# A change to a kernel

A Trainium2 kernel in raw Bass. Each change is traced through the code before it is run; then its result is given, and at the end why.

## The inputs

From the reference program:

~~~python
kernel_name = 'mk_adj_resnorm_d2_adj_r2_0e04cb'
~~~

The reference program's inputs, by name, type and shape:

~~~text
x: float32 [64, 128, 256]
adj: int32 [64, 128, 128]
L0_gnn_Wq: float32 [256, 256]
L0_gnn_Wk: float32 [256, 256]
L0_gnn_Wv: float32 [256, 256]
L0_gnn_Wo: float32 [256, 256]
L1_gnn_attn_w: float32 [3, 512]
L1_gnn_attn_b: float32 [3]
L1_gnn_W1: float32 [3, 256, 1024]
L1_gnn_b1: float32 [3, 1024]
L1_gnn_W2: float32 [3, 1024, 256]
L1_gnn_b2: float32 [3, 256]
L1_gnn_g1: float32 [3, 256]
L1_gnn_beta1: float32 [3, 256]
L1_gnn_g2: float32 [3, 256]
L1_gnn_beta2: float32 [3, 256]
~~~

## The kernel

This version passes the check below. Parts that the changes do not touch are left out, as marked.

~~~python
from contextlib import ExitStack
import concourse.bass as bass
from concourse import mybir
F32 = mybir.dt.float32
F32R = mybir.dt.float32r
I32 = mybir.dt.int32
ALU = mybir.AluOpType
ACT = mybir.ActivationFunctionType
P = 128
GROUP = 4
EPS = 1e-5
MASKED = -1e30
FFB = [0, 1, 2, 0, 1, 2, 0, 1]
START = 1
LOWEST = -3.0e38
def split_product(pe, out, w, x, w_of, x_of, ks=(0, 1)):
    terms = [(a, b, k) for k in ks for a, b in ((0, 0), (0, 1), (1, 0))]
    for n, (a, b, k) in enumerate(terms):
        last = pe.matmul(out, w_of(w[a], k), x_of(x[b], k), start=(n == 0 and k == 0),
                         stop=(n == len(terms) - 1 and k == 1))
    return last
def gnn_kernel(nc, x_in, adj, Wq, Wk, Wv, Wo, attn_w, attn_b, W1, b1, W2, b2, g1, beta1, g2, beta2, out):
    B, N, D = x_in.shape
    L, F = b1.shape
    NH = 8
    DK = D // NH
    KT = D // P
    FT = F // P
    NG = B // GROUP
    TOK = GROUP * N
    T = L * NG
    SCALE = 1.0 / float(DK) ** 0.5
    assert N == P and KT == 2 and TOK == 512 and FT == 8 and NG % 2 == 0
    hist = nc.dram_tensor("hist", [T + NG, GROUP, N, D], F32).ap()
    mask_hist = nc.dram_tensor("mask_hist", [NG, GROUP, N, N], F32).ap()
# ... lines 36 to 38 left out
    def layer_of(t):
        l = t >> (NG.bit_length() - 1)
        return l if isinstance(l, int) else nc.s_assert_within(
            l, 0, L - 1, skip_runtime_bounds_check_because="t is a step, below L * NG")
    def block_of(dram, t):
        return dram[bass.ds(t, 1)].rearrange("o j p d -> p (o j) d")
    with ExitStack() as whole:
        def tensor_maker(ctx, stage=""):
            return lambda name, shape, dt=F32: ctx.enter_context(nc.sbuf_tensor(stage + name, shape, dt))
        def sem_maker(ctx):
            return lambda *names: [ctx.enter_context(nc.semaphore(n)) for n in names]
        sb, sems = tensor_maker(whole), sem_maker(whole)
        ps = whole.enter_context(nc.psum_tensor("ps", [P, 8, 512], F32))
        ident = sb("ident", [P, P])
# ... lines 53 to 55 left out
        affine = sb("affine", [P, L, 5, D])
# ... lines 57 to 63 left out
        xo = [sb(f"xo{i}", [P, GROUP, D]) for i in range(2)]
        XW = D + 2
# ... lines 66 to 68 left out
        ab = [sb(f"ab{i}", [P, 1]) for i in range(2)]
        g_ld = sems("g_ld_even", "g_ld_odd")
        mask1_st = sems("mask1_st_even", "mask1_st_odd")
        mv_out, ln_chain, ln_out = sems("mv_out", "ln_chain", "ln_out")
        ident_set, const_ld, w_ld, aff_set, zeros_set = sems("ident_set", "const_ld", "w_ld", "aff_set", "zeros_set")
        stored = sems("stored_even", "stored_odd")
        def load_layer_weights(e, layer):
            e.dma_start(w1_raw[:], W1[bass.ds(layer, 1)].rearrange("o (k p) f -> p (o k) f", p=P)).then_inc(w_ld, 16)
            e.dma_start(w2_raw[:], W2[bass.ds(layer, 1)].rearrange("o (m p) d -> p (o m) d", p=P)).then_inc(w_ld, 16)
        def load_step(e, t, par, half):
            e.wait_ge(stored[par], START + 16 * (half + 1))
# ... lines 80 to 82 left out
            e.dma_start(aw[par][:].rearrange("p a d -> p (a d)"),
                        attn_w[bass.ds(l, 1), :].to_broadcast([P, 2 * D])).then_inc(g_ld[par], 16)
            e.dma_start(ab[par][:], attn_b[bass.ds(l, 1)].rearrange("(a o) -> a o", o=1).to_broadcast([P, 1])).then_inc(g_ld[par], 16)
        fence_dve = sb("fence_dve", [P, 192])
        holds = {"dve": 0, "pool": 0}
# ... lines 88 to 92 left out
        def hold_pool(e, sem, value):
            e.wait_ge(sem, value)
            n = holds["pool"] = holds["pool"] + 1
            e.tensor_tensor(fence_pool[:, n:n + 1], half_neg[:, 0:1], half_neg[:, 0:1], ALU.add)
        def layernorm_on_pool(e, chain, n0, stats, inv, y, dest, done=None):
            e.tensor_scalar(inv[:, 0, :], stats[:, :, 1], EPS, None, ALU.add).then_inc(chain, 1)
            e.tensor_scalar(inv[:, 1, :], stats[:, :, 0], -1.0, None, ALU.mult).then_inc(chain, 1)
            e.wait_ge(chain, n0 + 1)
            e.tensor_tensor(inv[:, 2, :], inv[:, 0, :], half_neg[:], ALU.pow).then_inc(chain, 1)
            e.wait_ge(chain, n0 + 3)
            e.tensor_tensor(inv[:, 3, :], inv[:, 1, :], inv[:, 2, :], ALU.mult).then_inc(chain, 1)
            hold_pool(e, chain, n0 + 4)
            for j in range(GROUP):
                last = e.tensor_scalar(dest[:, j, :], y[:, j, 0:D], inv[:, 2, j:j + 1], inv[:, 3, j:j + 1],
                                       ALU.mult, ALU.add)
            last.then_inc(chain if done is None else done, 1)
# ... lines 109 to 112 left out
        with ExitStack() as ctx:
# ... lines 114 to 148 left out
            S = ps[:, 0:4, 0:2 * N]
            A = [ps[:, 4, :], ps[:, 5, :]]
            PB = [ps[:, 6, :], ps[:, 7, :]]
            def steps(e, body, first=0):
                with e.Fori(first, NG // 2 - 1) as q:
                    for par in range(2):
                        body(q, par, True, True)
                body(NG // 2 - 1, 0, True, False)
                body(NG // 2 - 1, 1, False, False)
# ... lines 158 to 180 left out
                def body(q, par, more):
                    t = 2 * q + par
                    if more:
                        e.wait_ge(xT_made, 2 * (t + 2))
                        e.dma_start(xq[:], block_of(x_g, t + 2)).then_inc(xq_ld, 16)
                    e.wait_ge(masks_made, 2 * (t + 1))
                    e.dma_start(block_of(mask_hist, t), mask1[par][:]).then_inc(mask1_st[par], 16)
                    if more:
                        e.wait_ge(y_out, START + GROUP * (t + 1))
                        load(t + 2, par)
                    if not isinstance(t, int) or t < NG - 1:
                        e.wait_ge(ln_out, START + t + 1)
                        e.dma_start(block_of(hist, t), xo[par][:]).then_inc(stored[par], 16)
# ... lines 194 to 227 left out
                def body(q, par, a1, a2):
                    t = 2 * q + par
                    if a1:
                        e.wait_ge(masks_made, 2 * (t + 1))
                        e.wait_ge(peaked, GROUP * t + 1)
                        make_masks(q + (par + 1) // 2, 1 - par, t + 1)
                    if isinstance(t, int) and t == NG - 1:
                        return
                    e.wait_ge(stored[par], START + 16 * q)
                    ln_group(e, t, par)
# ... lines 238 to 343 left out
                def exps(i, b, half):
                    for h in range(4 - 4 * half, 8 - 4 * half):
                        ins = e.activation(probs[b][:, h, :], probs[b][:, h, :], ACT.Exp, bias=neg_peak[b][:, h:h + 1],
                                           scale=SCALE, accum_out=den[b][:, h:h + 1])
                    ins.then_inc(exped, 1)
                def body(q, par, a1, a2):
                    t = 2 * q + par
                    for j, i, has1, _ in graphs(q, par, a1):
                        if j > 0 and a1:
                            proj_copy(t + 1, 1 - par, 2 * (j - 1))
                            proj_copy(t + 1, 1 - par, 2 * (j - 1) + 1)
                        e.wait_ge(pT_made, 2 * i + 1)
                        e.copy(probsT[:, 4:8, :].rearrange("p h n -> p (h n)"), PB[1]).then_inc(pT_out_b, 1)
                        if j == 3 and a2:
                            for k in range(KT):
                                xT_hi(t + 2, k)
                        if has1 and j < 3:
                            e.wait_ge(peaked, i + 2)
                            exps(i + 1, (j + 1) % 2, 0)
                        e.wait_ge(rdenT_made, i + 1)
                        e.copy(rdenT[:], PB[1][:, 0:D].rearrange("p (k n) -> p k n", k=KT)).then_inc(rdenT_out, 1)
                        if has1:
                            if j == 3:
                                e.wait_ge(peaked, i + 2)
                                exps(i + 1, (j + 1) % 2, 0)
                            exps(i + 1, (j + 1) % 2, 1)
# ... lines 370 to 388 left out
            def _(e):
# ... lines 390 to 424 left out
                def body(q, par, a1, a2, before=True):
                    t = 2 * q + par
                    for j, i, _, (has2, t2, par2, j2) in graphs(q, par, a1):
                        e.wait_ge(exped, 2 * i + 2)
                        e.reciprocal(rden[:], den[j % 2][:]).then_inc(den_inv, 1)
                        e.wait_ge(den_inv, i + 1)
                        e.tensor_copy(rden_cols[:], rden[:].rearrange("p (h o) -> p h o", o=1)
                                      .to_broadcast([P, NH, DK])).then_inc(rden_out, 1)
                        e.wait_ge(pT_made, 2 * i + 2)
                        e.tensor_copy(probsT[:, 0:4, :].rearrange("p h n -> p (h n)"), PB[0]).then_inc(pT_out_a, 1)
                        if j == 0 and before:
                            statistics(i - 1, 1 - par, GROUP - 1)
                        if j == 3 and a2:
                            xT_lo(t + 2)
                        e.wait_ge(rdenT_out, START + i + 1)
                        e.wait_ge(pv_made, i + 1)
                        e.scalar_tensor_tensor(out=att[:].rearrange("p k n -> p (k n)"), in0=PB[0][:, 0:D], scalar=0.0,
                                               in1=rdenT[:].rearrange("p k n -> p (k n)"), op0=ALU.max, op1=ALU.mult).then_inc(att_out, 1)
                        e.wait_ge(att_out, i + 1)
                        e.tensor_copy(attT[0][:], att[:]).then_inc(attT_hi_out, 1)
                        e.wait_ge(attT_hi_out, i + 1)
                        e.tensor_tensor(attT[1][:], att[:], attT[0][:].bitcast(F32), ALU.subtract).then_inc(attT_lo_out, 1)
                        if j == 0 and before:
                            e.wait_ge(ln_out, START + t - 1)
                        if j == 0:
                            e.wait_ge(x_ld[par], 32 * (q + 1))
                        def residual(i=i, j=j):
                            e.wait_ge(wo_made, i + 1)
                            e.tensor_tensor(y[par][:, j, :], PB[0][:, 0:D], xl[par][:, j, :], ALU.add).then_inc(y_out, 1)
                        if has2:
                            masked_scores(i + 2, t2, par2, j2, residual, at=4 if j == GROUP - 1 else NH)
                        else:
                            residual()
                        if j < GROUP - 1:
                            statistics(i, par, j)
# ... lines 460 to 469 left out
        with ExitStack() as ctx:
            sb = tensor_maker(ctx, "gnn_")
            W = [sb("w1_hi", [P, KT, F], F32R), sb("w1_lo", [P, KT, F], F32R)]
            V = [sb("w2_hi", [P, FT, D], F32R), sb("w2_lo", [P, FT, D], F32R)]
            x, mask = gx, gmask
            warm = sb("warm", [P, 2])
            junk = sb("junk", [P, GROUP, 2, D])
            s_i = sb("s_i", [P, GROUP])
            s_j = sb("s_j", [P, GROUP])
            u = sb("u", [P, GROUP, N])
            top = sb("top", [P, GROUP])
            small = sb("small", [P, 5, GROUP])
            zeros = sb("zeros", [P, GROUP])
            e1 = sb("e1", [P, GROUP, N])
            e2 = sb("e2", [P, GROUP, N])
            pT = sb("pT", [P, GROUP, N])
            rden = sb("grden", [P, GROUP])
            y1 = sb("res1", [P, GROUP, D])
            y2 = sb("res2", [P, GROUP, D])
            norm = sb("norm", [P, GROUP, D])
            n1 = sb("n1", [P, GROUP, D])
# ... lines 491 to 509 left out
                    "recip_out", "y1_out", "bn1_out", "mv1_out", "ln1", "n1_out", "hb_out", "hT_made", "hT_hi_out",
                    "hT_lo_out", "ff2_made", "y2_out", "bn2_out", "mv2_out", "ln2", "norm2_out", "x_out")))
            FF1 = [ps[:, i, :] for i in range(3)]
            FF2 = [ps[:, 3, 0:D], ps[:, 4, 0:D]]
            AGG = [ps[:, 5, :], ps[:, 6, :]]
            TB = ps[:, 7, :]
            HT = [TB, AGG[0]]
            FIRST = (L - 1) * NG
            def steps(e, body, new_layer=lambda l: None, peel_layer_end=False, peel_last_layer=False):
                pairs = NG // 2
                with e.Fori(0, L - 1) as l:
                    new_layer(l)
                    with e.Fori(0, pairs - peel_layer_end) as p:
                        for par in range(2):
                            body(l * pairs + p, par, True, True, False, False)
                    if peel_layer_end:
                        for par in range(2):
                            body(l * pairs + (pairs - 1), par, True, True, par == 1, False)
                new_layer(L - 1)
                first = (L - 1) * pairs
                if peel_last_layer:
                    for par in range(2):
                        body(first, par, True, True, False, par == 1)
                with e.Fori(first + peel_last_layer, L * pairs - 1) as q:
                    for par in range(2):
                        body(q, par, True, True, False, peel_last_layer)
                body(L * pairs - 1, 0, True, False, False, True)
                body(L * pairs - 1, 1, False, False, False, True)
            def ahead(q, par, d):
                return 2 * q + (par + d), (par + d) % 2, q + (par + d) // 2
            block = ctx.enter_context(nc.Block())
            @block.sync
            def _(e):
# ... lines 543 to 549 left out
                def store_x(q, par):
                    t = 2 * q + par
                    e.wait_ge(x_out, t + 1)
                    e.dma_start(block_of(hist, t + NG), xo[par][:]).then_inc(stored[par], 16)
                def store_out(q, par):
                    t1, p1, h1 = ahead(q, par, -1)
# ... lines 556 to 560 left out
                e.wait_ge(ln_out, START + NG)
                e.dma_start(block_of(hist, NG - 1), xo[1][:]).then_inc(stored[1], 16)
                for t in range(2):
                    e.dma_start(fin[t][:], block_of(hist, t)).then_inc(fin_ld[t], 16)
# ... lines 565 to 589 left out
            def _(e):
# ... lines 591 to 595 left out
                e.sem_inc(fin_out, START)
                e.wait_ge(aff_set, 1)
                def row(l, n):
                    return affine[:, bass.ds(l, 1), n, :].to_broadcast([P, GROUP, D])
                def ln_attention(t1, par1):
                    l = layer_of(t1)
                    hold_pool(e, mv1_out, t1 + 1)
                    if not isinstance(t1, int):
                        hold_pool(e, hT_made, 2 * t1)
                    layernorm_on_pool(e, ln1, 5 * t1, mv1, inv, y1, n1, n1_out)
                    e.wait_ge(n1_out, t1 + 1)
                    e.tensor_tensor(hb[par1][:], n1[:], row(l, 0), ALU.mult).then_inc(ln1, 1)
                    e.wait_ge(ln1, 5 * t1 + 5)
                    e.tensor_tensor(hb[par1][:], hb[par1][:], row(l, 2), ALU.add).then_inc(hb_out, 1)
                    e.wait_ge(hb_out, t1 + 1)
                def ln_ffn(t, par, half, last_layer):
                    l = layer_of(t)
                    hold_pool(e, mv2_out, t + 1)
                    layernorm_on_pool(e, ln2, 5 * t, mv2, inv, y2, norm, norm2_out)
                    e.wait_ge(norm2_out, START + t + 1)
                    e.tensor_tensor(norm[:], norm[:], row(l, 3), ALU.mult).then_inc(ln2, 1)
                    e.wait_ge(ln2, 5 * t + 5)
                    e.wait_ge(stored[par], START + 16 * (T // 2 if last_layer else half + NG // 2))
                    e.tensor_tensor(xo[par][:], norm[:], row(l, 4), ALU.add).then_inc(x_out, 1)
                    e.wait_ge(x_out, t + 1)
                def final_norm(t1, par1):
                    hold_pool(e, mv3_out, t1 - FIRST + 1)
                    layernorm_on_pool(e, ln3, 4 * (t1 - FIRST), mv3, inv, fin[par1], fin[par1], fin_out)
                    e.wait_ge(fin_out, START + t1 - FIRST + 1)
                def body(q, par, a1, a2, layer_end, final):
                    if a1:
                        t1, p1, _ = ahead(q, par, 1)
                        ln_attention(t1, p1)
                    if final:
                        t1, p1, _ = ahead(q, par, -1)
                        final_norm(t1, p1)
                    ln_ffn(2 * q + par, par, q, final or isinstance(q, int))
# ... lines 633 to 636 left out
            def _(e):
                def probs_T(t1):
                    e.wait_ge(p_out, t1 + 1)
                    for j in range(GROUP):
                        mm = e.transpose(TB[:, j * N:(j + 1) * N], e1[:, j, :], ident[:])
                    mm.then_inc(pT_made, 1)
                def aggregate(t1, par1, j):
                    if j == 0:
                        e.wait_ge(pT_out, t1 + 1)
                    if j >= 2:
                        e.wait_ge(y1_out, GROUP * t1 + j - 1)
                    e.matmul(AGG[j % 2][:, 0:XW], pT[:, j, :], x[par1][:, j, :], start=True, stop=True).then_inc(agg_made, 1)
                def spread_sj(t2):
                    e.wait_ge(aij_out, t2 + 1)
                    for j in range(GROUP):
                        mm = e.transpose(TB[:, j * N:(j + 1) * N], s_j[:, j:j + 1].to_broadcast([P, N]), ident[:])
                    mm.then_inc(sjT_made, 1)
                def transpose_h(t1):
                    e.wait_ge(n1_out, t1 + 1)
                    for k in range(KT):
                        for j in range(GROUP):
                            mm = e.transpose(HT[k][:, j * N:(j + 1) * N], n1[:, j, k * P:(k + 1) * P], ident[:])
                        mm.then_inc(hT_made, 1)
                def ffn2(t, j, a2):
                    e.wait_ge(y2_out, START + GROUP * t + (j - 1 if j >= 2 else 0))
                    terms = [(m, a, b) for m in range(FT) for a, b in ((0, 0), (0, 1), (1, 0))]
                    for n, (m, a, b) in enumerate(terms):
                        if j == 1 and m == FT // 2 and (a, b) == (0, 0) and a2:
                            spread_sj(t + 2)
                        if j == 0 and (a, b) == (0, 0):
                            e.wait_ge(g_lo_out, FT * t + m + 1)
                        mm = e.matmul(FF2[j % 2], g[a][:, m, j * N:(j + 1) * N], V[b][:, m, :],
                                      start=(n == 0), stop=(n == len(terms) - 1))
                    mm.then_inc(ff2_made, 1)
                def body(q, par, a1, a2, layer_end, final):
                    t = 2 * q + par
                    t1, p1, _ = ahead(q, par, 1)
                    e.wait_ge(hT_hi_out, 2 * (t + 1))
                    e.wait_ge(hT_lo_out, 2 * (t + 1))
                    if a1:
                        probs_T(t1)
                    e.wait_ge(w_split, 2 * layer_of(t) + 1)
                    for m in range(FT):
                        if m >= 3:
                            e.wait_ge(g_lo_out, FT * t + m - 2)
                        split_product(e, FF1[FFB[m]], W, hT, lambda w, k: w[:, k, m * P:(m + 1) * P],
                                      lambda x_, k: x_[:, k, :]).then_inc(ff1_made, 1)
                        if a1:
                            for j in {0: (0, 1), 3: (2,), 4: (3,)}.get(m, ()):
                                aggregate(t1, p1, j)
                    e.wait_ge(w_split, 2 * layer_of(t) + 2)
                    for j in range(GROUP):
                        if j == 3 and a1:
                            if a2:
                                e.wait_ge(u_out, t + 3)
                            transpose_h(t1)
                        ffn2(t, j, a2)
                e.wait_ge(x_ones, 2)
                spread_sj(0)
                probs_T(0)
                for j in range(GROUP):
                    aggregate(0, 0, j)
                spread_sj(1)
                e.wait_ge(u_out, 2)
                transpose_h(0)
                steps(e, body)
            @block.scalar
            def _(e):
                def copy_pT(t1):
                    e.wait_ge(pT_made, t1 + 1)
                    e.copy(pT[:].rearrange("p j n -> p (j n)"), TB).then_inc(pT_out, 1)
                def exps(t2):
                    e.wait_ge(bias_out, t2 + 1)
                    for j in range(GROUP):
                        e.activation(e1[:, j, :], u[:, j, :], ACT.Exp, bias=small[:, 3, j:j + 1])
                        ins = e.activation(e2[:, j, :], u[:, j, :], ACT.Exp, bias=small[:, 4, j:j + 1], scale=0.2)
                    ins.then_inc(exp_out, 1)
                def gelu_table(n):
                    e.activation(warm[:, n:n + 1], half_neg[:, 0:1], ACT.Gelu)
                def hT_hi(t1):
                    l = layer_of(t1)
                    for k in range(KT):
                        gain, shift = g1_cols[:, bass.ds(l, 1), k], beta1_cols[:, bass.ds(l, 1), k]
                        e.wait_ge(hT_made, 2 * t1 + k + 1)
                        e.activation(hT[0][:, k, :], HT[k], ACT.Identity, bias=shift, scale=gain)
                        e.activation(HT[k], HT[k], ACT.Identity, bias=shift, scale=gain).then_inc(hT_hi_out, 1)
                def body(q, par, a1, a2, layer_end, final):
                    t = 2 * q + par
                    l = layer_of(t)
                    if par == 0:
                        gelu_table(0)
                    if a1:
                        copy_pT(t + 1)
                    for m in range(FT):
                        e.wait_ge(ff1_made, 8 * t + m + 1)
                        bias = b1_cols[:, bass.ds(l, 1), m]
                        e.activation(g[0][:, m, :], FF1[FFB[m]], ACT.Gelu, bias=bias)
                        e.activation(FF1[FFB[m]], FF1[FFB[m]], ACT.Gelu, bias=bias).then_inc(gelu_out, 1)
                    if a2:
                        exps(t + 2)
                    if a1:
                        hT_hi(t + 1)
                        if par == 0:
                            gelu_table(1)
# ... lines 741 to 746 left out
            def _(e):
                def attention_sums(t2, par2, half2, j):
                    if j == 0:
                        e.wait_ge(g_ld[par2], 64 * (half2 + 1))
                    for n, s in ((0, s_i), (1, s_j)):
                        ins = e.tensor_tensor_reduce(out=junk[:, j, n, :], in0=x[par2][:, j, 0:D], in1=aw[par2][:, n, :],
                                                     scale=1.0, scalar=0.0, op0=ALU.mult, op1=ALU.add,
                                                     accum_out=s[:, j:j + 1])
                    if j == GROUP - 1:
                        ins.then_inc(aij_out, 1)
                def masked_sums(t2, par2):
                    hold_dve(e, sjT_made, t2 + 1)
                    for j in range(GROUP):
                        ins = e.tensor_tensor_reduce(out=u[:, j, :], in0=TB[:, j * N:(j + 1) * N], in1=mask[par2][:, j, :],
                                                     scale=1.0, scalar=LOWEST, op0=ALU.add, op1=ALU.max,
                                                     accum_out=top[:, j:j + 1])
                    ins.then_inc(u_out, 1)
                    e.wait_ge(aij_out, t2 + 1)
                    e.scalar_tensor_tensor(out=small[:, 0, :], in0=s_i[:], scalar=ab[par2][:, 0:1], in1=zeros[:],
                                           op0=ALU.add, op1=ALU.add).then_inc(bias_step, 1)
                    e.wait_ge(u_out, t2 + 1)
                    e.scalar_tensor_tensor(out=small[:, 1, :], in0=s_i[:], scalar=ab[par2][:, 0:1], in1=top[:],
                                           op0=ALU.add, op1=ALU.add).then_inc(bias_step, 1)
                    e.wait_ge(bias_step, 3 * t2 + 2)
                    e.scalar_tensor_tensor(out=small[:, 2, :], in0=small[:, 1, :], scalar=0.2, in1=small[:, 1, :],
                                           op0=ALU.mult, op1=ALU.max).then_inc(bias_step, 1)
                    e.wait_ge(bias_step, 3 * t2 + 3)
                    e.scalar_tensor_tensor(out=small[:, 3, :], in0=s_i[:], scalar=ab[par2][:, 0:1], in1=small[:, 2, :],
                                           op0=ALU.add, op1=ALU.subtract)
                    e.scalar_tensor_tensor(out=small[:, 4, :], in0=small[:, 0, :], scalar=0.2, in1=small[:, 2, :],
                                           op0=ALU.mult, op1=ALU.subtract).then_inc(bias_out, 1)
                def probs_max(t1):
                    e.wait_ge(exp_out, t1 + 1)
                    e.scalar_tensor_tensor(out=e1[:].rearrange("p j n -> p (j n)"), in0=e1[:].rearrange("p j n -> p (j n)"),
                                           scalar=0.0, in1=e2[:].rearrange("p j n -> p (j n)"),
                                           op0=ALU.max, op1=ALU.max).then_inc(p_out, 1)
                def residual1(t1, par1, j):
                    n = GROUP * t1 + j
                    bank = AGG[j % 2]
                    e.wait_ge(agg_made, n + 1)
                    e.reciprocal(rden[:, j:j + 1], bank[:, D:D + 1]).then_inc(recip_out, 1)
                    e.wait_ge(recip_out, n + 1)
                    e.scalar_tensor_tensor(out=y1[:, j, :], in0=bank[:, 0:D], scalar=rden[:, j:j + 1],
                                           in1=x[par1][:, j, 0:D], op0=ALU.mult, op1=ALU.add).then_inc(y1_out, 1)
                def stats1(t1, j):
                    e.wait_ge(y1_out, GROUP * t1 + j + 1)
                    e.bn_stats(st1[:, j, :], y1[:, j, :]).then_inc(bn1_out, 1)
                def mean_variance1(t1):
                    hold_dve(e, bn1_out, GROUP * (t1 + 1))
                    for j in range(GROUP):
                        ins = e.bn_aggr(mv1[:, j, :], st1[:, j, :])
                    ins.then_inc(mv1_out, 1)
                def residual2(t, par, j):
                    n = GROUP * t + j
                    if j == 0:
                        e.wait_ge(hb_out, t + 1)
                        e.wait_ge(norm2_out, START + t)
                    e.wait_ge(ff2_made, n + 1)
                    e.tensor_tensor(y2[:, j, :], FF2[j % 2], hb[par][:, j, :], ALU.add).then_inc(y2_out, 1)
                def stats2(t, j):
                    e.wait_ge(y2_out, START + GROUP * t + j + 1)
                    e.bn_stats(st2[:, j, :], y2[:, j, :]).then_inc(bn2_out, 1)
                def gelu_lo(t, m):
                    e.wait_ge(gelu_out, 8 * t + m + 1)
                    e.tensor_tensor(g[1][:, m, :], FF1[FFB[m]], g[0][:, m, :].bitcast(F32), ALU.subtract).then_inc(g_lo_out, 1)
                def hT_lo(t1):
                    for k in range(KT):
                        e.wait_ge(hT_hi_out, 2 * t1 + k + 1)
                        e.tensor_tensor(hT[1][:, k, :], HT[k], hT[0][:, k, :].bitcast(F32), ALU.subtract).then_inc(hT_lo_out, 1)
                def final_sum(q, par):
                    t1, p1, h1 = ahead(q, par, -1)
                    e.wait_ge(x_out, t1 + 1)
                    e.wait_ge(fin_ld[p1], 16 * (h1 - FIRST // 2 + 1))
                    e.tensor_tensor(fin[p1][:], fin[p1][:], xo[p1][:], ALU.add).then_inc(fin_sum, 1)
                def final_statistics(q, par):
                    t1, p1, _ = ahead(q, par, -1)
                    n = t1 - FIRST
                    e.wait_ge(fin_sum, n + 1)
                    for j in range(GROUP):
                        ins = e.bn_stats(st3[:, j, :], fin[p1][:, j, :])
                    ins.then_inc(bn3_out, 1)
                    e.wait_ge(fin_out, START + n)
                    hold_dve(e, bn3_out, n + 1)
                    for j in range(GROUP):
                        ins = e.bn_aggr(mv3[:, j, :], st3[:, j, :])
                    ins.then_inc(mv3_out, 1)
                def split_w1(l, n):
                    k = n % 2
                    if n < 2:
                        if n == 0:
                            e.wait_ge(w_ld, 32 * (l + 1))
                        e.tensor_copy(W[0][:, k, :], w1_raw[:, k, :]).then_inc(w_hi_set, 1)
                    else:
                        e.wait_ge(w_hi_set, 3 * l + k + 1)
                        ins = e.tensor_tensor(W[1][:, k, :], w1_raw[:, k, :], W[0][:, k, :].bitcast(F32), ALU.subtract)
                        if n == 3:
                            ins.then_inc(w_split, 1)
                def body(q, par, a1, a2, layer_end, final):
                    t = 2 * q + par
                    t1, p1, _ = ahead(q, par, 1)
                    t2, p2, h2 = ahead(q, par, 2)
                    for m in range(FT):
                        gelu_lo(t, m)
                        if a1 and m == 0:
                            e.wait_ge(n1_out, t1)
                        if a1 and m < GROUP:
                            residual1(t1, p1, m)
                        if a1 and 1 <= m <= GROUP:
                            stats1(t1, m - 1)
                        if a1 and m == GROUP:
                            mean_variance1(t1)
                        if a2:
                            for j in {5: (0,), 6: (1,), 7: (2, 3)}.get(m, ()):
                                attention_sums(t2, p2, h2, j)
                    residual2(t, par, 0)
                    if a2:
                        masked_sums(t2, p2)
                    if final:
                        final_sum(q, par)
                    if layer_end:
                        split_w1(layer_of(t1), 0)
                    residual2(t, par, 1)
                    if layer_end:
                        split_w1(layer_of(t1), 1)
                    if final:
                        final_statistics(q, par)
                    if a2:
                        probs_max(t2)
                    residual2(t, par, 2)
                    if layer_end:
                        split_w1(layer_of(t1), 2)
                        split_w1(layer_of(t1), 3)
                    if a1:
                        hT_lo(t1)
                    for j in range(3):
                        stats2(t, j)
                    residual2(t, par, 3)
                    stats2(t, 3)
                    hold_dve(e, bn2_out, GROUP * (t + 1))
                    for j in range(GROUP):
                        ins = e.bn_aggr(mv2[:, j, :], st2[:, j, :])
                    ins.then_inc(mv2_out, 1)
                def new_layer(l):
                    e.wait_ge(w_ld, 32 * (l + 1))
                    e.tensor_copy(V[0][:], w2_raw[:]).then_inc(w_hi_set, 1)
                    e.wait_ge(w_hi_set, 3 * l + 3)
                    e.tensor_tensor(V[1][:], w2_raw[:], V[0][:].bitcast(F32), ALU.subtract).then_inc(w_split, 1)
                e.sem_inc(y2_out, START)
                e.memset(zeros[:], 0.0).then_inc(zeros_set, 1)
                e.wait_ge(zeros_set, 1)
                for j in range(GROUP):
                    attention_sums(0, 0, 0, j)
                masked_sums(0, 0)
                split_w1(0, 0)
                split_w1(0, 1)
                probs_max(0)
                split_w1(0, 2)
# ... lines 904 to 908 left out
                for j in range(GROUP):
                    attention_sums(1, 1, 0, j)
                masked_sums(1, 1)
                probs_max(1)
                hT_lo(0)
                steps(e, body, new_layer, peel_layer_end=True, peel_last_layer=True)
                final_sum(T // 2, 0)
                final_statistics(T // 2, 0)
def kernel(**inputs):
# ... lines 918 to 925 left out
    for name in names:
        a = np.ascontiguousarray(inputs[name])
        arrays[f"in_{name}"] = a
        args.append(nc.dram_tensor(f"in_{name}", a.shape, mybir.dt.from_np(a.dtype), kind="ExternalInput").ap())
    out = nc.dram_tensor("out", arrays["in_x"].shape, F32, kind="ExternalOutput").ap()
# ... lines 931 to 934 left out
~~~

## The check

Each version is built for the chip and then run in the instruction-level simulator with its race detector on. The run must end, and the outputs must be finite and agree with the reference within bounds. A version can fail by a data race, a semaphore race, a deadlock, NaN or inf, wrong values, a read of memory that it has not written, or a refusal by the build. The simulator fills memory that was never written with NaN and refuses most reads of bytes that still belong to an earlier tile.

## Change 1, to the kernel above

~~~diff
--- before.py
+++ after.py
@@ -70,7 +70,7 @@
         g_ld = sems("g_ld_even", "g_ld_odd")
         mask1_st = sems("mask1_st_even", "mask1_st_odd")
         mv_out, ln_chain, ln_out = sems("mv_out", "ln_chain", "ln_out")
-        ident_set, const_ld, w_ld, aff_set, zeros_set = sems("ident_set", "const_ld", "w_ld", "aff_set", "zeros_set")
+        ident_set, const_ld, w_ld, aff_set = sems("ident_set", "const_ld", "w_ld", "aff_set")
         stored = sems("stored_even", "stored_odd")
         def load_layer_weights(e, layer):
             e.dma_start(w1_raw[:], W1[bass.ds(layer, 1)].rearrange("o (k p) f -> p (o k) f", p=P)).then_inc(w_ld, 16)
@@ -474,14 +474,10 @@
             x, mask = gx, gmask
             warm = sb("warm", [P, 2])
             junk = sb("junk", [P, GROUP, 2, D])
-            s_i = sb("s_i", [P, GROUP])
             s_j = sb("s_j", [P, GROUP])
             u = sb("u", [P, GROUP, N])
-            top = sb("top", [P, GROUP])
             small = sb("small", [P, 5, GROUP])
-            zeros = sb("zeros", [P, GROUP])
             e1 = sb("e1", [P, GROUP, N])
-            e2 = sb("e2", [P, GROUP, N])
             pT = sb("pT", [P, GROUP, N])
             rden = sb("grden", [P, GROUP])
             y1 = sb("res1", [P, GROUP, D])
@@ -510,8 +506,10 @@
                     "recip_out", "y1_out", "bn1_out", "mv1_out", "ln1", "n1_out", "hb_out", "hT_made", "hT_hi_out",
                     "hT_lo_out", "ff2_made", "y2_out", "bn2_out", "mv2_out", "ln2", "norm2_out", "x_out")))
             FF1 = [ps[:, i, :] for i in range(3)]
-            FF2 = [ps[:, 3, 0:D], ps[:, 4, 0:D]]
+            FF2 = [ps[:, 3, 0:D], ps[:, 3, D:2 * D]]
+            e2 = ps[:, 4, :]
             AGG = [ps[:, 5, :], ps[:, 6, :]]
+            s_i, top, z, peak = [ps[:, 6, D + 64 + GROUP * i:D + 64 + GROUP * (i + 1)] for i in range(4)]
             TB = ps[:, 7, :]
             HT = [TB, AGG[0]]
             FIRST = (L - 1) * NG
@@ -521,20 +519,20 @@
                     new_layer(l)
                     with e.Fori(0, pairs - peel_layer_end) as p:
                         for par in range(2):
-                            body(l * pairs + p, par, True, True, False, False)
+                            body(l * pairs + p, par, 3, False, False)
                     if peel_layer_end:
                         for par in range(2):
-                            body(l * pairs + (pairs - 1), par, True, True, par == 1, False)
+                            body(l * pairs + (pairs - 1), par, 3, par == 1, False)
                 new_layer(L - 1)
                 first = (L - 1) * pairs
                 if peel_last_layer:
                     for par in range(2):
-                        body(first, par, True, True, False, par == 1)
-                with e.Fori(first + peel_last_layer, L * pairs - 1) as q:
+                        body(first, par, 3, False, par == 1)
+                with e.Fori(first + peel_last_layer, L * pairs - 2) as q:
                     for par in range(2):
-                        body(q, par, True, True, False, peel_last_layer)
-                body(L * pairs - 1, 0, True, False, False, True)
-                body(L * pairs - 1, 1, False, False, False, True)
+                        body(q, par, 3, False, peel_last_layer)
+                for t in range(T - 4, T):
+                    body(t // 2, t % 2, T - 1 - t, False, True)
             def ahead(q, par, d):
                 return 2 * q + (par + d), (par + d) % 2, q + (par + d) // 2
             block = ctx.enter_context(nc.Block())
@@ -596,7 +594,7 @@
                 e.sem_inc(fin_out, START)
                 e.wait_ge(aff_set, 1)
                 def row(l, n):
-                    return affine[:, bass.ds(l, 1), n, :].to_broadcast([P, GROUP, D])
+                    return affine[:, bass.ds(l, 1), n, :].rearrange("p o d -> p (o d)")
                 def ln_attention(t1, par1):
                     l = layer_of(t1)
                     hold_pool(e, mv1_out, t1 + 1)
@@ -604,26 +602,34 @@
                         hold_pool(e, hT_made, 2 * t1)
                     layernorm_on_pool(e, ln1, 5 * t1, mv1, inv, y1, n1, n1_out)
                     e.wait_ge(n1_out, t1 + 1)
-                    e.tensor_tensor(hb[par1][:], n1[:], row(l, 0), ALU.mult).then_inc(ln1, 1)
+                    for j in range(GROUP):
+                        ins = e.tensor_tensor(hb[par1][:, j, :], n1[:, j, :], row(l, 0), ALU.mult)
+                    ins.then_inc(ln1, 1)
                     e.wait_ge(ln1, 5 * t1 + 5)
-                    e.tensor_tensor(hb[par1][:], hb[par1][:], row(l, 2), ALU.add).then_inc(hb_out, 1)
+                    for j in range(GROUP):
+                        ins = e.tensor_tensor(hb[par1][:, j, :], hb[par1][:, j, :], row(l, 2), ALU.add)
+                    ins.then_inc(hb_out, 1)
                     e.wait_ge(hb_out, t1 + 1)
                 def ln_ffn(t, par, half, last_layer):
                     l = layer_of(t)
                     hold_pool(e, mv2_out, t + 1)
                     layernorm_on_pool(e, ln2, 5 * t, mv2, inv, y2, norm, norm2_out)
                     e.wait_ge(norm2_out, START + t + 1)
-                    e.tensor_tensor(norm[:], norm[:], row(l, 3), ALU.mult).then_inc(ln2, 1)
+                    for j in range(GROUP):
+                        ins = e.tensor_tensor(norm[:, j, :], norm[:, j, :], row(l, 3), ALU.mult)
+                    ins.then_inc(ln2, 1)
                     e.wait_ge(ln2, 5 * t + 5)
                     e.wait_ge(stored[par], START + 16 * (T // 2 if last_layer else half + NG // 2))
-                    e.tensor_tensor(xo[par][:], norm[:], row(l, 4), ALU.add).then_inc(x_out, 1)
+                    for j in range(GROUP):
+                        ins = e.tensor_tensor(xo[par][:, j, :], norm[:, j, :], row(l, 4), ALU.add)
+                    ins.then_inc(x_out, 1)
                     e.wait_ge(x_out, t + 1)
                 def final_norm(t1, par1):
                     hold_pool(e, mv3_out, t1 - FIRST + 1)
                     layernorm_on_pool(e, ln3, 4 * (t1 - FIRST), mv3, inv, fin[par1], fin[par1], fin_out)
                     e.wait_ge(fin_out, START + t1 - FIRST + 1)
-                def body(q, par, a1, a2, layer_end, final):
-                    if a1:
+                def body(q, par, more, layer_end, final):
+                    if more >= 1:
                         t1, p1, _ = ahead(q, par, 1)
                         ln_attention(t1, p1)
                     if final:
@@ -648,6 +654,7 @@
                     e.matmul(AGG[j % 2][:, 0:XW], pT[:, j, :], x[par1][:, j, :], start=True, stop=True).then_inc(agg_made, 1)
                 def spread_sj(t2):
                     e.wait_ge(aij_out, t2 + 1)
+                    e.wait_ge(pT_out, t2 - 1)
                     for j in range(GROUP):
                         mm = e.transpose(TB[:, j * N:(j + 1) * N], s_j[:, j:j + 1].to_broadcast([P, N]), ident[:])
                     mm.then_inc(sjT_made, 1)
@@ -657,23 +664,25 @@
                         for j in range(GROUP):
                             mm = e.transpose(HT[k][:, j * N:(j + 1) * N], n1[:, j, k * P:(k + 1) * P], ident[:])
                         mm.then_inc(hT_made, 1)
-                def ffn2(t, j, a2):
+                def ffn2(t, j, more):
                     e.wait_ge(y2_out, START + GROUP * t + (j - 1 if j >= 2 else 0))
                     terms = [(m, a, b) for m in range(FT) for a, b in ((0, 0), (0, 1), (1, 0))]
                     for n, (m, a, b) in enumerate(terms):
-                        if j == 1 and m == FT // 2 and (a, b) == (0, 0) and a2:
-                            spread_sj(t + 2)
+                        if j == 2 and m == FT // 2 and (a, b) == (0, 0) and more >= 1:
+                            if more >= 2:
+                                e.wait_ge(u_out, t + 3)
+                            transpose_h(t + 1)
                         if j == 0 and (a, b) == (0, 0):
                             e.wait_ge(g_lo_out, FT * t + m + 1)
                         mm = e.matmul(FF2[j % 2], g[a][:, m, j * N:(j + 1) * N], V[b][:, m, :],
                                       start=(n == 0), stop=(n == len(terms) - 1))
                     mm.then_inc(ff2_made, 1)
-                def body(q, par, a1, a2, layer_end, final):
+                def body(q, par, more, layer_end, final):
                     t = 2 * q + par
                     t1, p1, _ = ahead(q, par, 1)
                     e.wait_ge(hT_hi_out, 2 * (t + 1))
                     e.wait_ge(hT_lo_out, 2 * (t + 1))
-                    if a1:
+                    if more >= 1:
                         probs_T(t1)
                     e.wait_ge(w_split, 2 * layer_of(t) + 1)
                     for m in range(FT):
@@ -681,22 +690,25 @@
                             e.wait_ge(g_lo_out, FT * t + m - 2)
                         split_product(e, FF1[FFB[m]], W, hT, lambda w, k: w[:, k, m * P:(m + 1) * P],
                                       lambda x_, k: x_[:, k, :]).then_inc(ff1_made, 1)
-                        if a1:
+                        if more >= 1:
                             for j in {0: (0, 1), 3: (2,), 4: (3,)}.get(m, ()):
                                 aggregate(t1, p1, j)
+                        if more >= 2 and m == 5:
+                            spread_sj(t + 2)
                     e.wait_ge(w_split, 2 * layer_of(t) + 2)
                     for j in range(GROUP):
-                        if j == 3 and a1:
-                            if a2:
-                                e.wait_ge(u_out, t + 3)
-                            transpose_h(t1)
-                        ffn2(t, j, a2)
+                        ffn2(t, j, more)
+                def first_spread(t2):
+                    e.wait_ge(aij_out, t2 + 1)
+                    for j in range(GROUP):
+                        mm = e.transpose(TB[:, j * N:(j + 1) * N], s_j[:, j:j + 1].to_broadcast([P, N]), ident[:])
+                    mm.then_inc(sjT_made, 1)
                 e.wait_ge(x_ones, 2)
-                spread_sj(0)
+                first_spread(0)
                 probs_T(0)
                 for j in range(GROUP):
                     aggregate(0, 0, j)
-                spread_sj(1)
+                first_spread(1)
                 e.wait_ge(u_out, 2)
                 transpose_h(0)
                 steps(e, body)
@@ -709,7 +721,7 @@
                     e.wait_ge(bias_out, t2 + 1)
                     for j in range(GROUP):
                         e.activation(e1[:, j, :], u[:, j, :], ACT.Exp, bias=small[:, 3, j:j + 1])
-                        ins = e.activation(e2[:, j, :], u[:, j, :], ACT.Exp, bias=small[:, 4, j:j + 1], scale=0.2)
+                        ins = e.activation(e2[:, j * N:(j + 1) * N], u[:, j, :], ACT.Exp, bias=small[:, 4, j:j + 1], scale=0.2)
                     ins.then_inc(exp_out, 1)
                 def gelu_table(n):
                     e.activation(warm[:, n:n + 1], half_neg[:, 0:1], ACT.Gelu)
@@ -720,21 +732,21 @@
                         e.wait_ge(hT_made, 2 * t1 + k + 1)
                         e.activation(hT[0][:, k, :], HT[k], ACT.Identity, bias=shift, scale=gain)
                         e.activation(HT[k], HT[k], ACT.Identity, bias=shift, scale=gain).then_inc(hT_hi_out, 1)
-                def body(q, par, a1, a2, layer_end, final):
+                def body(q, par, more, layer_end, final):
                     t = 2 * q + par
                     l = layer_of(t)
                     if par == 0:
                         gelu_table(0)
-                    if a1:
+                    if more >= 1:
                         copy_pT(t + 1)
                     for m in range(FT):
                         e.wait_ge(ff1_made, 8 * t + m + 1)
                         bias = b1_cols[:, bass.ds(l, 1), m]
                         e.activation(g[0][:, m, :], FF1[FFB[m]], ACT.Gelu, bias=bias)
                         e.activation(FF1[FFB[m]], FF1[FFB[m]], ACT.Gelu, bias=bias).then_inc(gelu_out, 1)
-                    if a2:
+                    if more >= 2:
                         exps(t + 2)
-                    if a1:
+                    if more >= 1:
                         hT_hi(t + 1)
                         if par == 0:
                             gelu_table(1)
@@ -748,6 +760,8 @@
                 def attention_sums(t2, par2, half2, j):
                     if j == 0:
                         e.wait_ge(g_ld[par2], 64 * (half2 + 1))
+                        if not isinstance(t2, int) or t2:
+                            e.wait_ge(sjT_made, t2)
                     for n, s in ((0, s_i), (1, s_j)):
                         ins = e.tensor_tensor_reduce(out=junk[:, j, n, :], in0=x[par2][:, j, 0:D], in1=aw[par2][:, n, :],
                                                      scale=1.0, scalar=0.0, op0=ALU.mult, op1=ALU.add,
@@ -761,25 +775,26 @@
                                                      scale=1.0, scalar=LOWEST, op0=ALU.add, op1=ALU.max,
                                                      accum_out=top[:, j:j + 1])
                     ins.then_inc(u_out, 1)
+                def attention_shifts(t2, par2):
                     e.wait_ge(aij_out, t2 + 1)
-                    e.scalar_tensor_tensor(out=small[:, 0, :], in0=s_i[:], scalar=ab[par2][:, 0:1], in1=zeros[:],
-                                           op0=ALU.add, op1=ALU.add).then_inc(bias_step, 1)
+                    e.tensor_scalar(small[:, 0, :], s_i, ab[par2][:, 0:1], None, ALU.add)
+                    e.tensor_scalar(small[:, 1, :], s_i, ab[par2][:, 0:1], 0.2, ALU.add, ALU.mult).then_inc(bias_step, 1)
+                    e.wait_ge(bias_step, 3 * t2 + 1)
                     e.wait_ge(u_out, t2 + 1)
-                    e.scalar_tensor_tensor(out=small[:, 1, :], in0=s_i[:], scalar=ab[par2][:, 0:1], in1=top[:],
-                                           op0=ALU.add, op1=ALU.add).then_inc(bias_step, 1)
+                    e.tensor_tensor(z, top, small[:, 0, :], ALU.add)
+                    e.scalar_tensor_tensor(out=small[:, 2, :], in0=top, scalar=0.2, in1=small[:, 1, :],
+                                           op0=ALU.mult, op1=ALU.add).then_inc(bias_step, 1)
                     e.wait_ge(bias_step, 3 * t2 + 2)
-                    e.scalar_tensor_tensor(out=small[:, 2, :], in0=small[:, 1, :], scalar=0.2, in1=small[:, 1, :],
-                                           op0=ALU.mult, op1=ALU.max).then_inc(bias_step, 1)
+                    e.tensor_tensor(peak, z, small[:, 2, :], ALU.max).then_inc(bias_step, 1)
                     e.wait_ge(bias_step, 3 * t2 + 3)
-                    e.scalar_tensor_tensor(out=small[:, 3, :], in0=s_i[:], scalar=ab[par2][:, 0:1], in1=small[:, 2, :],
-                                           op0=ALU.add, op1=ALU.subtract)
-                    e.scalar_tensor_tensor(out=small[:, 4, :], in0=small[:, 0, :], scalar=0.2, in1=small[:, 2, :],
-                                           op0=ALU.mult, op1=ALU.subtract).then_inc(bias_out, 1)
+                    e.scalar_tensor_tensor(out=small[:, 3, :], in0=peak, scalar=-1.0, in1=small[:, 0, :],
+                                           op0=ALU.mult, op1=ALU.add)
+                    e.scalar_tensor_tensor(out=small[:, 4, :], in0=peak, scalar=-1.0, in1=small[:, 1, :],
+                                           op0=ALU.mult, op1=ALU.add).then_inc(bias_out, 1)
                 def probs_max(t1):
                     e.wait_ge(exp_out, t1 + 1)
-                    e.scalar_tensor_tensor(out=e1[:].rearrange("p j n -> p (j n)"), in0=e1[:].rearrange("p j n -> p (j n)"),
-                                           scalar=0.0, in1=e2[:].rearrange("p j n -> p (j n)"),
-                                           op0=ALU.max, op1=ALU.max).then_inc(p_out, 1)
+                    e.tensor_tensor(e1[:].rearrange("p j n -> p (j n)"), e2, e1[:].rearrange("p j n -> p (j n)"),
+                                    ALU.max).then_inc(p_out, 1)
                 def residual1(t1, par1, j):
                     n = GROUP * t1 + j
                     bank = AGG[j % 2]
@@ -841,42 +856,49 @@
                         ins = e.tensor_tensor(W[1][:, k, :], w1_raw[:, k, :], W[0][:, k, :].bitcast(F32), ALU.subtract)
                         if n == 3:
                             ins.then_inc(w_split, 1)
-                def body(q, par, a1, a2, layer_end, final):
+                def body(q, par, more, layer_end, final):
                     t = 2 * q + par
                     t1, p1, _ = ahead(q, par, 1)
-                    t2, p2, h2 = ahead(q, par, 2)
+                    t2, p2, _ = ahead(q, par, 2)
+                    t3, p3, h3 = ahead(q, par, 3)
                     for m in range(FT):
                         gelu_lo(t, m)
-                        if a1 and m == 0:
+                        if more >= 1 and m == 0:
                             e.wait_ge(n1_out, t1)
-                        if a1 and m < GROUP:
+                        if more >= 1 and m < GROUP:
                             residual1(t1, p1, m)
-                        if a1 and 1 <= m <= GROUP:
+                        if more >= 1 and 1 <= m <= GROUP:
                             stats1(t1, m - 1)
-                        if a1 and m == GROUP:
+                        if more >= 1 and m == GROUP:
                             mean_variance1(t1)
-                        if a2:
-                            for j in {5: (0,), 6: (1,), 7: (2, 3)}.get(m, ()):
-                                attention_sums(t2, p2, h2, j)
+                        if more >= 2 and m == 5:
+                            masked_sums(t2, p2)
+                        if more >= 2 and m == 6:
+                            attention_shifts(t2, p2)
+                    if more >= 3:
+                        attention_sums(t3, p3, h3, 0)
                     residual2(t, par, 0)
-                    if a2:
-                        masked_sums(t2, p2)
+                    if more >= 2:
+                        probs_max(t2)
                     if final:
                         final_sum(q, par)
                     if layer_end:
                         split_w1(layer_of(t1), 0)
+                    if more >= 3:
+                        attention_sums(t3, p3, h3, 1)
                     residual2(t, par, 1)
                     if layer_end:
                         split_w1(layer_of(t1), 1)
                     if final:
                         final_statistics(q, par)
-                    if a2:
-                        probs_max(t2)
+                    if more >= 3:
+                        attention_sums(t3, p3, h3, 2)
+                        attention_sums(t3, p3, h3, 3)
                     residual2(t, par, 2)
                     if layer_end:
                         split_w1(layer_of(t1), 2)
                         split_w1(layer_of(t1), 3)
-                    if a1:
+                    if more >= 1:
                         hT_lo(t1)
                     for j in range(3):
                         stats2(t, j)
@@ -892,11 +914,10 @@
                     e.wait_ge(w_hi_set, 3 * l + 3)
                     e.tensor_tensor(V[1][:], w2_raw[:], V[0][:].bitcast(F32), ALU.subtract).then_inc(w_split, 1)
                 e.sem_inc(y2_out, START)
-                e.memset(zeros[:], 0.0).then_inc(zeros_set, 1)
-                e.wait_ge(zeros_set, 1)
                 for j in range(GROUP):
                     attention_sums(0, 0, 0, j)
                 masked_sums(0, 0)
+                attention_shifts(0, 0)
                 split_w1(0, 0)
                 split_w1(0, 1)
                 probs_max(0)
@@ -909,8 +930,11 @@
                 for j in range(GROUP):
                     attention_sums(1, 1, 0, j)
                 masked_sums(1, 1)
+                attention_shifts(1, 1)
                 probs_max(1)
                 hT_lo(0)
+                for j in range(GROUP):
+                    attention_sums(2, 0, 1, j)
                 steps(e, body, new_layer, peel_layer_end=True, peel_last_layer=True)
                 final_sum(T // 2, 0)
                 final_statistics(T // 2, 0)
~~~

### Trace

1. Hunks in order.
- `zeros_set`, `zeros`, and the SBUF `s_i`, `top`, `e2` go.
- `FF2` moves to the two halves of bank 3; `e2` becomes bank 4; `s_i, top, z, peak` become columns 320 to 335 of bank 6, beside `AGG[1]`.
- `steps` passes `more` (3, then 3, 2, 1, 0 for the last four steps).
- Pool: whole-tile operations with `row` are split by `j`.
- PE: `spread_sj(t+2)` moves to m = 5, `transpose_h` into `ffn2` j = 2; `first_spread` is for the prologue.
- ACT: `e2` is indexed flat, flags renamed.
- DVE: sums run three steps ahead, masked sums and shifts move to m = 5 and 6, shifts are rewritten, `probs_max` reads PSUM. The prologue gains `attention_sums(2, 0, 1, j)`.

2. New operands. `tensor_tensor(z, top, small[:, 0, :])`, the `small[:, 2, :]` form and `tensor_tensor(peak, z, small[:, 2, :])` have one PSUM tensor input each. So has `probs_max`, with `e2` from PSUM and `e1` from SBUF. The Trainium skill's PSUM page allows VectorE one PSUM tensor input and fp32 writes there. No Pool operand lies in PSUM. Nothing illegal is found in the printed operands.

3. Arithmetic of the shifts. small0 = s+b and small1 = 0.2(s+b). z = top+s+b, small2 = 0.2top+0.2(s+b), peak = max of the two. small3 = small0-peak and small4 = small1-peak. These equal the old values. small1 and small0 are covered by `bias_step >= 3*t2+1`, small2 and z by 3*t2+2, peak by 3*t2+3. Three increments per step remain. Values agree.

4. `s_j` and `s_i` overwritten early? For t=0, `attention_sums(3, ...)` waits `sjT_made >= 3`, reached by `spread_sj(2)` at m = 5 of body 0. The reads of `s_i` for step 2 are at m = 6 on the same queue, before the write, with later waits on their results. The prologue call for step 2 waits `sjT_made >= 2`, met by `first_spread(1)`. `aij_out` becomes 4 after the sums of step 3, and body 1's spread asks 4. The last body with more=3 is T-4, whose sums are for T-1. Counts match.

5. TB. `spread_sj(t+2)` waits `pT_out >= t+1`, while `copy_pT(t+1)` raises it to t+2. Is the wait one short? `aggregate(t1, p1, 0)` already waited `pT_out >= t1 + 1` = t+2 earlier on PE, so the copy is done. `transpose_h(t+1)` then waits `u_out >= t+3`, which is `masked_sums(t+2)` finished. When more is 1 there was no spread, and the same `pT_out` wait protects TB. The next body waits `hT_hi_out` and `hT_lo_out` before `probs_T`. TB holds.

6. `e1`, `e2`, `u`, `small`. ACT `exps(t+2)` waits `bias_out >= t+3`. The preceding `probs_max(t+1)` is in the previous DVE body, and its `p_out` reaches PE's `probs_T(t+1)`, the copy and `aggregate`, whose result `residual1` waits for before m = 5. So both old reads are complete before the new bias. `masked_sums` overwrites `u` only after `exp_out` was awaited by `probs_max`. No overlap on bank 4 appears.

7. Inputs three ahead. `attention_sums(t3)` reads `x[p3]`, the buffer that `residual1(t1)` finished with in the same m loop. `h3` for (q,0) is q+1 and for (q,1) is q+2, matching t3>>1. Whether the loader can fill the buffer this early depends on `load_ahead` and sync's loop, which are left out. No claim rests on them.

8. Bank 6. In a body, can PE aggregate while DVE touches `s_i` or `top`? `aggregate` j = 3 is at m = 4 and `masked_sums` waits for the m = 5 spread, so they are apart. The sums of t3 precede `hT_lo(t1)` on DVE, and the next PE body waits `hT_lo_out >= 2(t+2)`, so they are apart too. The start flag clears bits only: columns 320 to 335 keep their data.

9. Prologue at bank 6. DVE runs `probs_max(1)`, `hT_lo(0)`, then eight reduces of `attention_sums(2, 0, 1, j)`, four of them writing `s_i` in bank 6. PE body 0 waits `hT_hi_out >= 2`, `hT_lo_out >= 2`, `p_out >= 2`, `pT_out >= 2` and `w_split >= 1`. None waits for those sums. `aggregate(1, 1, 1)` at m = 0 writes columns 0 to 257 of bank 6. DVE writes columns 320 to 323 of it with no order between them. This is an unordered same-bank pair, likely to overlap in time.

10. Bank 3. Previously `FF2[0]` was bank 3 and `FF2[1]` bank 4. Now both lie in bank 3, all four quadrants. PE finishes `ffn2(t, 0)` and increments `ff2_made` to 4t+1. `ffn2(t, 1)` begins with `e.wait_ge(y2_out, START + GROUP * t + (j - 1 if j >= 2 else 0))`, which for j = 1 is START+4t, the value already required for j = 0. At t = 0 it is START, set by `sem_inc`. PE therefore goes straight on writing columns 256 to 511.

11. Meanwhile DVE does `e.wait_ge(ff2_made, n + 1)` with n = 4t and reads `FF2[0]`, columns 0 to 255 of the same bank, in `residual2(t, 0)`. Does a new wait hold PE back? The spread that once stood inside j = 1 is gone, and nothing replaces it. For j = 2, PE waits START+4t+1, so `residual2(t, 0)` is done, but `residual2(t, 1)` may be reading `FF2[1]` while PE writes `FF2[0]`. For j = 3 and `residual2(t, 2)` it is the same, at every step.

12. Is that allowed because the bytes differ? The Trainium skill's PSUM page says that a TensorE write and a VectorE read in one bank and quadrant collide even at disjoint columns, raise an error and give wrong reads; guarding must be by bank. Each `ffn2` has 24 matmuls of 256 columns, far longer than DVE's response to `ff2_made`, so the overlap is real. The accumulation itself is sound: the two groups are never open together.

13. Weighing. Values, counts and the TB handover hold. The two unordered same-bank pairs are those of steps 9 and 10 to 12; the prologue pair is met first, and the `FF2` pair recurs in every step with nothing to order it. The forecast is a PSUM bank conflict between PE and DVE. The remaining doubts are the unseen loader and how strictly disjoint columns of one bank are judged.

Verdict before the run: it fails with a data race (chance of passing: 27 in 100).

### Result

The version failed with a data race.

~~~text
PsumBankConflict: PSUM bank conflict (core 0): PE WRITE(ps) and the earlier DVE WRITE(ps) both use PSUM bank 6, partitions 0-31, and nothing orders them: the earlier instruction is DVE instruction #1882 and engine PE is only synchronized with DVE instructions through #1869.
Prior Instruction I-6295 : DVE TENSOR_TENSOR_REDUCE out=[dt.float32@gnn_junk_set+1536:[[2048, 128], [1, 256]], dt.float32@ps_set+3395:[[4096, 128], [1, 1]]] in=[dt.float32@x0_set+774:[[1032, 128], [1, 256]], dt.float32@aw0_set:[[512, 128], [1, 256]], 0, 1] isa_opcode=174 verify=True op_name=TENSOR_TENSOR_REDUCE rd1_en=True subdim=0 shape=CustomDveShape.TTSS imm2=0.0 row=2 perf_max=0 stateful=False 
Current Instruction I-3921 :  PE Matmult out=[dt.float32@ps_set+3072:[[4096, 128], [1, 258]]] in=[dt.float32@x1_set+258:[[1032, 128], [1, 258]], dt.float32@gnn_pT_set+128:[[512, 128], [1, 128]]] start_tensor_calc=True stop_tensor_calc=True tile_size=(128, 128) tile_position=(0, 0)  update:S[g_agg_made]++1
Current Instruction Traceback:
  File 
~~~

## Trying a fix

Step 9: PE I-3921 is `aggregate(1, 1, 1)`, the earlier DVE I-6295 (#1882) writes `s_i` column 3; PE knows DVE only through #1869. PE must await `aij_out` 3, after `transpose_h(0)`, which those sums need. Steps 10 to 12 need `y2_out` for every previous half.

~~~diff
--- before.py
+++ after.py
@@ -666,5 +666,5 @@
                         mm.then_inc(hT_made, 1)
                 def ffn2(t, j, more):
-                    e.wait_ge(y2_out, START + GROUP * t + (j - 1 if j >= 2 else 0))
+                    e.wait_ge(y2_out, START + GROUP * t + j)
                     terms = [(m, a, b) for m in range(FT) for a, b in ((0, 0), (0, 1), (1, 0))]
                     for n, (m, a, b) in enumerate(terms):
@@ -712,4 +712,5 @@
                 e.wait_ge(u_out, 2)
                 transpose_h(0)
+                e.wait_ge(aij_out, 3)
                 steps(e, body)
             @block.scalar
~~~

The first wait puts the prologue's `s_i` writes before body 0; later bodies have `hT_lo_out`. The second puts `residual2(t, j - 1)` before `ffn2(t, j)`, so bank 3 has one user at a time. Each residual needs only `ff2_made` of its own half and earlier work, so no cycle appears in the printed code. The risk left is the unseen loader, which must fill step t+3 within body t. Chance of passing: 80 in 100.

The patched version passed the check.

The run confirms that the patched version builds, ends and agrees, though it was not run on a chip. The patch cures both same-bank pairs, but the run tested the waits only together. "PE must await `aij_out` 3" is too strong: issuing the sums before `hT_lo(0)` would also order them. The first wait holds all of body 0; the second gives up overlapping `ffn2(t, j)` with `residual2(t, j - 1)`.

## Why change 1 failed

The rule that decides both pairs, in the message and on the Trainium skill's PSUM page, is that two engines need an order per bank and quadrant, not per byte.

Before the change `s_i` and `top` were in SBUF. The two `FF2` halves had banks 3 and 4, so the `y2_out` wait, which at j = 2 and 3 asks for the residual two before, was enough.

A chip would be harmed if the accesses coincide: that page reports an error, wrong reads and mostly dropped VectorE writes, the write case with disjoint columns seen on one host.

The trace in hindsight. The forecast was right. Step 9 decided it, and recounting the waits, the 24 matmuls, the 258 columns and the `h3` values confirms what the trace says of them.

The result settles the doubt in step 13 about disjoint columns: the checker judges by bank. The second fault, of steps 10 to 12, was not reached by the failing run, and the patched version closed it in the same patch, so no message shows it; the code supports it. Step 7 left the loader open because its lines are left out. The patched version ran to the end with those lines as they are, so the loader does fill the buffers early enough for the sums three steps ahead.

To carry over. When small vector results move into spare columns of a PSUM bank that matmuls also write, or two matmul outputs come to share a bank, check the order of every pair of accesses by different engines to one bank and quadrant, and check the prologue separately: a wait that covers the steady loop may be raised before the prologue's added writes.
